# A change to a kernel

A Trainium2 kernel in raw Bass. Each change is traced through the code before it is run; then its result is given, and at the end why.

## The inputs

The reference program's inputs, by name, type and shape:

~~~text
x: float32 [2, 1024, 256]
ctx_1024: float32 [2, 154, 256]
mask_BxSxS2_ik1: int32 [2, 1024, 154]
g_xattn: float32 [1]
g_ffn: float32 [1]
L0_xattn_Wq: float32 [256, 256]
L0_xattn_bq: float32 [256]
L0_xattn_Wk: float32 [256, 256]
L0_xattn_bk: float32 [256]
L0_xattn_Wv: float32 [256, 256]
L0_xattn_bv: float32 [256]
L0_ffn_Wfc_s: float32 [256, 1024]
L0_ffn_bfc_s: float32 [1024]
L0_ffn_Wproj_s: float32 [1024, 256]
L0_ffn_bproj_s: float32 [256]
L0_ffn_Wr: float32 [256, 8]
L0_ffn_Wfc: float32 [8, 256, 1024]
L0_ffn_bfc: float32 [8, 1024]
L0_ffn_Wproj: float32 [8, 1024, 256]
L0_ffn_bproj: float32 [8, 256]
~~~

## The kernel

This version passes the check below. Parts that the changes do not touch are left out, as marked.

~~~python
from contextlib import ExitStack
import concourse.bass as bass
from concourse import mybir
FP32 = mybir.dt.float32
FP32R = mybir.dt.float32r
INT32 = mybir.dt.int32
ALU = mybir.AluOpType
ACT = mybir.ActivationFunctionType
AX = mybir.AxisListType
P = 128
B, T, D = 2, 1024, 256
KV = 154
H, HD = 16, 16
NE = 8
TILES = B * T // P
GT = 2
GROUPS = TILES // GT
GN = GT * P
KC = D // P
HALVES = H * HD // P
HH = H // HALVES
HW = HH * KV
HEADS = [(0, 3), (3, 3), (6, 2)]
NCH = -(-HW // P)
CHROWS = [min(P, HW - P * c) for c in range(NCH)]
CHUNKS = [(0, 4), (4, 4), (8, 2)]
STEPS = HALVES * GT
NB = len(HEADS)
UNITS = STEPS * NB
# ... lines 30 to 37 stand in the diff
KVR = KV - P
MASKED = 1e30
HID = 4 * D
HC = HID // P
PAIRS = HC // 2
# ... lines 43 to 57 left out
def build(nc, x, ctx_kv, mask, g_xattn, g_ffn, wq, bq, wk, bk, wv, bv,
          wfc_s, bfc_s, wproj_s, bproj_s, wr, wfc, bfc, wproj, bproj, out):
    ctx = ExitStack()
    with ctx:
        def sb(name, shape, dt=FP32):
            return ctx.enter_context(nc.sbuf_tensor(name, shape, dt))
        def ps(name):
            return ctx.enter_context(nc.psum_tensor(name, [P, 512], FP32))
        def sem(name):
# ... lines 67 to 73 stand in the diff
        gate_x = sb("gate_x", [P, 1])
        tg_x = sb("tg_x", [P, 1])
        wr_raw = sb("wr_raw", [P, KC, NE])
        bq_neg = sb("bq_neg", [P, HALVES])
        wr_parts = sb("wr_parts", [P, KC, 2, NE], FP32R)
        ident = sb("ident", [P, P])
        ident_r = sb("ident_r", [P, P], FP32R)
        zeros = sb("zeros", [P, D])
        head_rows = sb("head_rows", [P, HH])
        neg_half = sb("neg_half", [P, GT])
        negmax = sb("negmax", [P, 2, GT, HALVES, HH])
        psums = sb("psums", [P, 2, GT, HALVES, HH])
# ... lines 86 to 106 left out
        y1 = xr = sb("rows", [P, BT, D])
        y1t_hi = xt_hi = sb("rows_turned_hi", [P, KC, BN], FP32R)
        y1t_lo = xt_lo = sb("rows_turned_lo", [P, KC, BN], FP32R)
        b1_now = sb("b1_now", [P, 2, HC])
        attention = ExitStack()
        def att_sb(name, shape, dt=FP32):
# ... lines 113 to 119 stand in the diff
        wq_hi = att_sb("wq_hi", [P, KC, D], FP32R)
        wq_lo = att_sb("wq_lo", [P, KC, D], FP32R)
        k_hi = att_sb("k_hi", [P, HALVES, B, KV], FP32R)
        k_lo = att_sb("k_lo", [P, HALVES, B, KV], FP32R)
# ... lines 124 to 133 stand in the diff
        w3 = tmp("w3", [P, 3, KC, D])
        ctx_a = tmp("ctx_a", [P, B, D])
        ctx_b = tmp("ctx_b", [KVR, B, D])
        mask_i = tmp("mask_i", [P, TILES, KV], INT32)
        wk_t = tmp("wk_t", [P, KC, D])
        wv_t = tmp("wv_t", [P, KC, D])
        ctx_t = tmp("ctx_t", [P, KC, B, KV])
        k_t = tmp("k_t", [P, HALVES, B, KV])
        early.close()
        y2 = att_sb("y2", [P, GT, D])
        y2t_hi = att_sb("y2t_hi", [P, KC, GN], FP32R)
        y2t_lo = att_sb("y2t_lo", [P, KC, GN], FP32R)
        ot = att_sb("ot", [P, HALVES, GN])
# ... lines 147 to 154 stand in the diff
        top = sb("top", [P, TILES, NE])
        top_i = sb("top_i", [P, TILES, NE], mybir.dt.uint32)
        top_f = sb("top_f", [P, TOPK, TILES])
        chosen = sb("chosen", [P, TOPK, TILES, NE])
        pj_hi, pj_lo = [sb("pj_hi_0", [P, HC, D], FP32R)], [sb("pj_lo_0", [P, HC, D], FP32R)]
# ... lines 160 to 164 left out
        both = sb("both", [P, TILES, NE])
# ... lines 166 to 198 left out
        t_bank = [ps(f"turned_{i}") for i in range(T_BANKS)]
        pv_bank, misc_bank = ps("products_pv"), ps("misc")
        ld_w = sem("ld_w")
        ld_c = sem("ld_c")
        ld_x = sem("ld_x")
        ld_m = sem("ld_m")
        ld_small = sem("ld_small")
        ld_v = [sem("ld_v_0"), sem("ld_v_1")]
        ld_x_next = sem("ld_x_next")
# ... lines 208 to 214 stand in the diff
        wq_ready = sem("wq_ready")
        wkv_ready = sem("wkv_ready")
        ctx_ready = sem("ctx_ready")
# ... lines 218 to 225 stand in the diff
        veps_ready = sem("veps_ready")
        rstd_ready = sem("rstd_ready")
        y1_ready = sem("y1_ready")
        y2_ready = sem("y2_ready")
        s_full = sem("s_full")
# ... lines 231 to 238 stand in the diff
        q_his = sem("q_his")
        q_first = sem("q_first")
        m_free = sem("m_free")
        ot_done = sem("ot_done")
        dv = sem("dv")
# ... lines 244 to 262 left out
        x_in = sem("x_in")
# ... lines 264 to 277 left out
        x_bank, y_bank, h_bank = t_bank[0], (pv_bank, t_bank[1]), (*s_bank, t_bank[2])
        M_ALL = 5 * GROUPS
        def m_base(g, before):
            return (2, 4, g * 5 - 3)[before]
        def hi_base(g, before):
            return (1, 2, g * 2 - 1)[before]
        def unit(v):
            n, i = divmod(v % UNITS, NB)
            return (n, i) + divmod(n, GT)
        def rows(c0, m):
            if CHROWS[c0 + m - 1] == CHROWS[c0]:
                return [(CHROWS[c0], c0, c0 + m)]
            return [(CHROWS[c0], c0, c0 + m - 1), (CHROWS[c0 + m - 1], c0 + m - 1, c0 + m)]
# ... lines 291 to 294 left out
        def _(sp):
            with nc.allow_non_contiguous_dma(reason="small columns"):
                for i, w in enumerate((wq, wk, wv)):
                    sp.dma_start(w3[:, i], w.rearrange("(o p) i -> p o i", p=P)).then_inc(ld_w, 16)
                sp.dma_start(ctx_a[:, :, :], ctx_kv[:, 0:P, :].rearrange("b p d -> p b d")).then_inc(ld_c, 16)
                sp.dma_start(ctx_b[:, :, :], ctx_kv[:, P:KV, :].rearrange("b p d -> p b d")).then_inc(ld_c, 16)
                sp.dma_start(X[:, 0:GT], x[0, 0:GN].rearrange("(t p) d -> p t d", p=P)).then_inc(ld_x, 16)
                sp.dma_start(bq_col[:, :], bq.rearrange("(o p) -> p o", p=P)).then_inc(ld_small, 16)
                sp.dma_start(bk_col[:, :], bk.rearrange("(o p) -> p o", p=P)).then_inc(ld_small, 16)
                sp.dma_start(bv_row[:, :], bv.rearrange("(a n) -> a n", a=1).to_broadcast([P, D])).then_inc(ld_small, 16)
                sp.dma_start(gate_x[:, :], g_xattn.rearrange("(a n) -> a n", a=1).to_broadcast([P, 1])).then_inc(ld_small, 16)
                sp.dma_start(wr_raw[:, :, :], wr.rearrange("(k p) e -> p k e", p=P)).then_inc(ld_small, 16)
                sp.dma_start(gate_f[:, :], g_ffn.rearrange("(a n) -> a n", a=1).to_broadcast([P, 1])).then_inc(ld_small, 16)
                sp.dma_start(b1_rows[0:NE * HC, :], bfc.rearrange("e (c p) -> (e c) p", p=P)).then_inc(ld_b1, 16)
# ... lines 309 to 325 stand in the diff
                for g in range(1, GROUPS):
# ... lines 327 to 337 stand in the diff
                        sp.dma_start(x_rows[bass.ds(g * GN, GN), :].rearrange("(t p) d -> p t d", p=P), y2[:, :, :]).then_inc(rows_stored, 16)
                for hf in range(HALVES):
                    load_v(0, hf)
                zero_v(1)
                blocks_of_v(1)
                sp.dma_start(b2_all[:, 0:NE, :], bproj.rearrange("(a e) n -> a e n", a=1).to_broadcast([P, NE, D])).then_inc(ld_b2, 16)
                sp.dma_start(b2_all[:, NE, :], bproj_s.rearrange("(a n) -> a n", a=1).to_broadcast([P, D])).then_inc(ld_b2, 16)
                store_y2(0, BG - 1)
                for hf in range(HALVES):
                    sp.wait_ge(pv_done, (BG - 1) * 2 + hf + 3)
# ... lines 348 to 354 left out
                def load_x(rows, r):
                    sp.dma_start(xr[:, :, :], rows[bass.ds(r, BN), :].rearrange("(t p) d -> p t d", p=P)).then_inc(x_in, 16)
                def expert(t):
                    return sp.value_load(block_e[0:1, bass.ds(t, 1)], min_val=0, max_val=NE - 1)
# ... lines 359 to 362 left out
                store_y2(BG - 1, GROUPS - 2)
                sp.wait_ge(rows_stored, 16 * (GROUPS - 1))
                load_x(x_rows, 0)
                store_y2(GROUPS - 2, GROUPS - 1)
                sp.wait_ge(xt_full, 1)
                load_x(x_rows, BN)
                store_y2(GROUPS - 1, GROUPS)
                sp.wait_ge(rows_stored, 16 * GROUPS + 16)
# ... lines 371 to 375 left out
                load_pj(1, wproj[bass.ds(e, 1)])
                load_fc(1, wfc[bass.ds(e, 1)])
                e = expert(1)
                sp.wait_ge(pj_ready, PAIRS)
                load_pj(0, wproj[bass.ds(e, 1)])
                sp.wait_ge(fc_ready, PAIRS)
                load_fc(0, wfc[bass.ds(e, 1)])
# ... lines 383 to 388 left out
                def routed(t):
                    def weights():
                        e = expert(t)
                        return wproj[bass.ds(e, 1)], wfc[bass.ds(e, 1)]
# ... lines 393 to 404 left out
                for j, (t0, t1) in enumerate(OUT_PARTS):
                    for k in range(TOPK):
                        sp.dma_start(zg[k][:, t0:t1, :], z_of[k, :, t0:t1]).then_inc(z_in[j], 16)
                for q, (t0, t1) in enumerate(OUT_PARTS):
# ... lines 409 to 412 left out
        def _(pool):
            nc.gpsimd.memset(zeros[:, :], 0.0).then_inc(consts, 1)
            nc.gpsimd.memset(ident[:, :], 0.0).then_inc(c_pool, 1)
            nc.gpsimd.memset(head_rows[:, :], 1.0).then_inc(c_pool, 1)
# ... lines 417 to 423 stand in the diff
            pool.sem_inc(rows_stored, 16)
            pool.sem_inc(h_act, PAIRS)
            pool.sem_inc(h_ready, PAIRS)
            pool.sem_inc(y_evac, BT)
            pool.sem_inc(y_full, 1)
# ... lines 429 to 431 left out
            nc.gpsimd.affine_select(out=head_rows[:, :], in_=head_rows[:, :], compare_op=ALU.is_ge, fill=0.0,
                                    base=0, pattern=[[-HD, HH]], channel_multiplier=1).then_inc(c_pool, 1)
            pool.wait_ge(c_pool, 4)
            nc.gpsimd.affine_select(out=head_rows[:, :], in_=head_rows[:, :], compare_op=ALU.is_ge, fill=0.0,
                                    base=HD - 1, pattern=[[HD, HH]], channel_multiplier=-1).then_inc(consts, 1)
# ... lines 437 to 451 left out
            for n, (b, hf) in enumerate(low_later):
# ... lines 453 to 455 left out
                nc.gpsimd.tensor_tensor(kb[:, b, 1, hf, :].rearrange("p (h k) -> p h k", k=KV),
                                        k_lo[:, hf, b:b + 1, :].bitcast(FP32).to_broadcast([P, HH, KV]),
                                        head_rows[:, :].unsqueeze(2).to_broadcast([P, HH, KV]), ALU.mult).then_inc(kb_ready[b][hf], 1)
            with pool.Fori(len(low_later), 2 * GROUPS) as n:
                power(n)
            def set_biases(par, e, first=False):
                if not first:
                    nc.gpsimd.tensor_copy(b1_now[:, par, :], b1_t[:, bass.ds(e * HC, HC)])
                nc.gpsimd.tensor_copy(b2_now[:, par, :], b2_all[:, bass.ds(e, 1), :]).then_inc(biases_set, 1)
# ... lines 465 to 469 left out
            def gather_x(t):
                pool.wait_ge(xt_full, t + FIRST)
                for i in range(BT):
                    nc.gpsimd.indirect_dma_start(out=xr[:, i, :], out_offset=None, in_=x_rows,
                                                 in_offset=bass.IndirectOffsetOnAxis(ap=src_row[:, BT * t + i:BT * t + i + 1], axis=0),
                                                 bounds_check=TILES * P - 1, oob_is_err=False).then_inc(xr_in, 16)
            def scatter_z(t, par):
                for i in range(BT):
                    nc.gpsimd.indirect_dma_start(out=z_rows, out_offset=bass.IndirectOffsetOnAxis(ap=dst_row[:, BT * t + i:BT * t + i + 1], axis=0),
# ... lines 479 to 483 left out
            pool.wait_ge(rows_stored, 16 * GROUPS + 16)
# ... lines 485 to 499 left out
        def _(pe):
            mm = nc.tensor.matmul
# ... lines 502 to 509 left out
            for k in range(KC):
                bank = (t_bank[2], t_bank[0])[k]
                for b in range(B):
                    nc.tensor.transpose(bank[:, b * KV:b * KV + P], ctx_a[:, b, k * P:(k + 1) * P], ident[:, :])
                    last = nc.tensor.transpose(bank[:, b * KV + P:(b + 1) * KV], ctx_b[:, b, k * P:(k + 1) * P], ident[0:KVR, 0:KVR])
# ... lines 515 to 521 left out
            def q_product(use):
                pe.wait_ge(m_free, use + 1)
                for hf in range(HALVES):
                    for k in range(KC):
                        for i, (w, y) in enumerate(((wq_hi, y1t_hi), (wq_lo, y1t_hi), (wq_hi, y1t_lo))):
                            last = mm(misc_bank[:, hf * GN:(hf + 1) * GN], w[:, k, hf * P:(hf + 1) * P], y[:, k, :],
# ... lines 528 to 533 left out
            for hf in range(HALVES):
                bank = (t_bank[1], pv_bank)[hf]
                for k in range(KC):
                    last = mm(bank[:, 0:B * KV], wk_t[:, k, hf * P:(hf + 1) * P], ctx_t[:, k].rearrange("p b k -> p (b k)"),
# ... lines 538 to 542 left out
            for bank, r0, n in ((t_bank[0], 0, P), (t_bank[1], P, KVR)):
                for b in range(B):
                    for k in range(KC):
                        last = mm(bank[0:n, b * D:(b + 1) * D], ctx_t[:, k, b, r0:r0 + n], wv_t[:, k, :], start=k == 0, stop=k == KC - 1)
                last.then_inc(prep_full, 1)
            pe.wait_ge(ld_b1, 32)
            nc.tensor.transpose(pv_bank[:, 0:(NE + 1) * HC], b1_rows[:, :], ident[0:(NE + 1) * HC, 0:(NE + 1) * HC]).then_inc(b1_full, 1)
            def scores(g, b, par, u):
# ... lines 551 to 553 left out
                pe.wait_ge(s_free, g * UNITS + u + 1)
                out = s_bank[u % S_BANKS][:, 0:nh * KV]
                cols = slice(h0 * KV, (h0 + nh) * KV)
                kh = kb[:, bass.ds(b, 1), 0, hf, cols]
                kl = kb[:, bass.ds(b, 1), 1, hf, cols]
                mm(out, qh, kh, start=True, stop=False)
                mm(out, qh, kl, start=False, stop=False)
                mm(out, ql, kh, start=False, stop=False)
                mm(out, ident_r[:, :], mask_big[:, bass.ds(g * GT + j, 1), :].to_broadcast([P, nh, KV]), start=False, stop=True)\
                    .then_inc(s_full, 1)
            def turn(g, v):
# ... lines 565 to 587 stand in the diff
                for hf in range(HALVES):
                    for j in range(GT):
                        last = nc.tensor.transpose(misc_bank[:, j * D + hf * P:j * D + (hf + 1) * P], ot[:, hf, j * P:(j + 1) * P], ident[:, :])
                last.then_inc(m_full, 1)
            def router_logits(use):
                pe.wait_ge(m_free, use + 1)
                for j in range(GT):
                    for k in range(KC):
                        for i, y in enumerate((y2t_hi, y2t_lo)):
                            last = mm(misc_bank[:, j * 2 * NE:(j + 1) * 2 * NE], y[:, k, j * P:(j + 1) * P],
                                      wr_parts[:, k].rearrange("p a e -> p (a e)"), start=k == 0 and i == 0, stop=k == KC - 1 and i == 1)
                last.then_inc(m_full, 1)
            def body(g, b, b_before, par, before, more):
                base = m_base(g, before)
                pe.wait_ge(q_first, g + 1)
                for u in range(UNITS):
                    if u == UNITS // 2 and not before:
                        pe.wait_ge(kb_ready[0][1], 2)
                    if u == UNITS // 2 and before < 2:
                        pe.wait_ge(m_free, base + 1)
                    if u == Q_UNIT and more:
                        q_product(base)
                    scores(g, b, par, u)
                    if u == 1 and before == 2:
                        pe.wait_ge(y2_ready, g - 1)
                        y_turned(base, y2)
# ... lines 614 to 625 stand in the diff
                        base += 1
                    if u == 10 and before:
                        out_turned(g, base)
                        base += 1
                    if u == LATE_T and not before:
# ... lines 631 to 639 stand in the diff
            body(1, 0, 0, 1, 1, True)
            for hf in range(HALVES):
                pe.wait_ge(kb_ready[1][hf], 2)
            with pe.Fori(1, GROUPS // 2 - 1) as i:
                body(i * 2, (i * 2) // BG, (i * 2 - 1) // BG, 0, 2, True)
                body(i * 2 + 1, (i * 2 + 1) // BG, (i * 2) // BG, 1, 2, True)
            body(GROUPS - 2, B - 1, B - 1, 0, 2, True)
            body(GROUPS - 1, B - 1, B - 1, 1, 2, False)
# ... lines 648 to 660 left out
            def first_layer(n, load, pairs):
                pe.wait_ge(xt_ready, n + 1)
                for p in pairs:
                    pe.wait_ge(fc_ready, load * PAIRS + p + 1)
                    pe.wait_ge(h_act, n * PAIRS + p + 1)
                    for c in (0, 1):
                        hid = slice((2 * p + c) * P, (2 * p + c + 1) * P)
                        for k in range(KC):
                            for i, (w, xx) in enumerate(((fc_hi, xt_hi), (fc_lo, xt_hi), (fc_hi, xt_lo))):
                                last = mm(h_bank[p][:, c * BN:(c + 1) * BN], w[:, k, hid], xx[:, k, :],
                                          start=k == 0 and i == 0, stop=k == KC - 1 and i == 2)
                    last.then_inc(h_full, 1)
            def second_layer(n, load, slot, tiles):
                for i in tiles:
                    pe.wait_ge(y_evac, n * BT + i + 1)
                    for c in range(HC):
# ... lines 677 to 679 left out
                        for j, (h, w) in enumerate(((ht_hi, pj_hi), (ht_hi, pj_lo), (ht_lo, pj_hi))):
                            last = mm(y_bank[i][:, 0:D], h[:, c, i * P:(i + 1) * P], w[slot][:, c, :], start=c == 0 and j == 0, stop=c == HC - 1 and j == 2)
                    last.then_inc(y_full, 1)
            def block_of(n, load, slot, next_x):
                first_layer(n, load, range(PAIRS))
# ... lines 685 to 699 stand in the diff
            first_layer(0, 0, range(PAIRS // 2, PAIRS))
            turn_x(1, "first")
            pe.wait_ge(y2_ready, GROUPS)
            y_turned(M_ALL - 2, y2)
            second_layer(0, 0, 0, (0,))
            router_logits(M_ALL - 1)
            def counts():
                pe.wait_ge(counts_in, 1)
                mm(misc_bank[:, 0:P], before_p[:, :], both[:, :, :].rearrange("p t e -> p (t e)"), start=True, stop=True)
                mm(misc_bank[:, P:2 * P], ones[:, :], both[:, :, :].rearrange("p t e -> p (t e)"), start=True, stop=True)\
# ... lines 710 to 715 left out
            def slot_table():
                pe.wait_ge(table_in, 1)
                for k in range(TOPK):
                    for t in range(TILES):
                        last = mm(misc_bank[:, 0:QS], row_hot[:, k, t, :], col_hot[:, k, t, :],
# ... lines 721 to 734 left out
        def _(act):
            A = nc.scalar.activation
            act.wait_ge(ld_small, 16 * 6)
            A(tg_x[:, :], gate_x[:, :], ACT.Tanh).then_inc(tanh_ready, 1)
            A(tg_f[:, :], gate_f[:, :], ACT.Tanh).then_inc(tanh_ready, 1)
            def hi_of(out, use):
                act.wait_ge(m_full, use + 1)
                A(out, misc_bank[:, :], ACT.Copy).then_inc(m_hi, 1)
            def q_hi_of(use, par):
                act.wait_ge(m_full, use + 1)
                for hf in range(HALVES):
                    last = A(q_hi[:, par, hf, :], misc_bank[:, hf * GN:(hf + 1) * GN], ACT.Identity, bias=bq_neg[:, hf:hf + 1])
                last.then_inc(q_his, 1)
            def kb_low(b, hf):
                for h in range(HH):
                    last = A(kb[:, b, 1, hf, h * KV:(h + 1) * KV], k_lo[:, hf, b, :], ACT.Copy, scale=head_rows[:, h:h + 1])
                last.then_inc(kb_ready[b][hf], 1)
            def exps(g, par, u):
                n, i, hf, j = unit(u)
                h0, nh = HEADS[i]
                if i == 0:
                    act.wait_ge(t_full, g * UNITS + u + 1)
                act.wait_ge(s_max, g * UNITS + u + 1)
                for h in range(h0, h0 + nh):
# ... lines 759 to 774 stand in the diff
            def fc_high(p, slot, arrivals):
                act.wait_ge(fc_in[slot], arrivals * 16)
                cols = slice(p * 2 * P, (p + 1) * 2 * P)
                A(fc_hi[:, :, cols], raw_fc[slot][:, :, cols], ACT.Copy).then_inc(fc_his, 1)
# ... lines 779 to 789 stand in the diff
                    if u == 9 and before == 1:
                        act.wait_ge(vx_in[1], VX_WRITES)
                    if u == 9 and before:
                        out_copied(g)
                        base += 1
# ... lines 795 to 797 left out
                    if shared_fc and u in FC_UNITS:
                        fc_high(u - FC_UNITS[0], 0, 1)
                    if u == 1 and before == 2:
                        hi_of(y2t_hi[:, :, :], base)
                        base += 2
# ... lines 803 to 812 stand in the diff
            act.wait_ge(prep_full, 4)
            A(ctx_t[:, 0], t_bank[2][:, 0:B * KV], ACT.Copy).then_inc(ctx_ready, 1)
            hi_of(y1t_hi[:, :, :], 0)
            act.wait_ge(k_ready, 1)
            A(k_hi[:, :, :, :], k_t[:, :, :, :], ACT.Copy).then_inc(k_hi_ready, 1)
# ... lines 818 to 823 left out
            with act.Fori(1, GROUPS // 2 - 1) as i:
                body(i * 2, 0, 2, True)
                body(i * 2 + 1, 1, 2, True)
            body(GROUPS - 2, 0, 2, True, True)
            body(GROUPS - 1, 1, 2, False)
            def split_x(n):
                act.wait_ge(xt_full, n + 1)
                A(xt_hi[:, :, :], x_bank[:, :].rearrange("p (k n) -> p k n", k=KC), ACT.Copy).then_inc(xt_his, 1)
            def hidden(n, par, p, biases):
# ... lines 833 to 836 left out
                for c in (0, 1):
                    last = A(h_f[:, p, c, :], h_bank[p][:, c * BN:(c + 1) * BN], ACT.Gelu_apprx_tanh,
                             bias=b1_now[:, par, 2 * p + c:2 * p + c + 1])
                last.then_inc(h_act, 1)
            def block_of(n, par, biases, following=None, next_x=True):
# ... lines 842 to 848 left out
                        pj_high(p + 2, *following)
                if next_x:
                    split_x(n + 1)
                if following:
# ... lines 853 to 859 stand in the diff
                pj_high(p, 0, 1)
            out_copied(GROUPS)
            for p in range(PAIRS):
                hidden(0, 0, p, None)
# ... lines 864 to 874 left out
        def _(dve):
# ... lines 876 to 891 left out
            def norm(tile, n, out, ready):
                dve.wait_ge(rstd_ready, n)
                for j in range(GT):
                    last = V.tensor_scalar(out[:, j, :], tile(j), mv[:, j, 0:1], rstd[:, j:j + 1],
                                           ALU.subtract, ALU.mult)
                last.then_inc(ready, 1)
            def lo_of(out, hi, n):
                dve.wait_ge(m_hi, n)
                V.tensor_tensor(out, misc_bank[:, :], hi.bitcast(FP32), ALU.subtract).then_inc(m_free, 1)
            def q_lo_of(g, par):
                dve.wait_ge(q_his, g + 1)
                for hf in range(HALVES):
                    last = V.scalar_tensor_tensor(q_lo[:, par, hf, :], misc_bank[:, hf * GN:(hf + 1) * GN], bq_neg[:, hf:hf + 1],
                                                  q_hi[:, par, hf, :].bitcast(FP32), ALU.add, ALU.subtract)
# ... lines 906 to 908 left out
            def kb_high(b, hf):
                V.tensor_tensor(kb[:, b, 0, hf, :].rearrange("p (h k) -> p h k", k=KV),
                                k_hi[:, hf, b:b + 1, :].bitcast(FP32).to_broadcast([P, HH, KV]),
                                head_rows[:, :].unsqueeze(2).to_broadcast([P, HH, KV]), ALU.mult).then_inc(kb_ready[b][hf], 1)
            def maxima(g, par, u):
                n, i, hf, j = unit(u)
                h0, nh = HEADS[i]
# ... lines 916 to 931 stand in the diff
                keep = some[:, :].unsqueeze(2).to_broadcast([P, GT, H])
                link(V.tensor_tensor(rden_all, psums[:, par].rearrange("p t a h -> p t (a h)"), keep, ALU.mult))
                link(V.reciprocal(rden_all, rden_all))
                link(V.tensor_tensor(rden_all, rden_all, keep, ALU.mult))
            def group_out(g, use):
                dve.wait_ge(m_full, use + 1)
                V.tensor_tensor(att[:, :, :].rearrange("p t (h d) -> p t h d", d=HD),
                                misc_bank[:, :].rearrange("p (t h d) -> p t h d", t=GT, d=HD),
                                rden_all.unsqueeze(3).to_broadcast([P, GT, H, HD]), ALU.mult).then_inc(m_free, 1)
                dve.wait_ge(m_free, use + 2)
                xg = X[:, bass.ds(g * GT, GT), :]
                link(V.scalar_tensor_tensor(xg, att[:, :, :], tg_x[:, 0:1], xg, ALU.mult, ALU.add))
            def tiles_of(g):
                return lambda j: X[:, bass.ds(g * GT + j, 1), :]
# ... lines 946 to 948 left out
            def fc_low(p, load, slot):
                cols = slice(p * 2 * P, (p + 1) * 2 * P)
                dve.wait_ge(fc_his, load * PAIRS + p + 1)
                V.tensor_tensor(fc_lo[:, :, cols], raw_fc[slot][:, :, cols], fc_hi[:, :, cols].bitcast(FP32), ALU.subtract)\
                 .then_inc(fc_ready, 1)
            def body(g, par, before, more, shared_fc=False):
                base, hi = m_base(g, before), hi_base(g, before)
                for u in range(UNITS):
# ... lines 957 to 959 left out
                    if u == 0 and before == 2:
                        second_norm(g - 2, g * 2)
                    if u == 2 and before == 2:
                        lo_of(y2t_lo[:, :, :], y2t_hi[:, :, :], hi + 1)
                        hi += 1
                    if u == 5 and before == 2:
                        logits_of(g - 2, base + 1)
                        base += 2
                    if u == 3 and before == 1:
                        dve.wait_ge(ld_x_rest, 16 * (GROUPS - 2))
                    if u == 10 and before == 1:
                        dve.wait_ge(tanh_ready, 1)
                        dve.wait_ge(vx_in[1], VX_WRITES)
                    if u == (3 if before else 4) and more:
                        norm_stats(tiles_of(g + 1))
                    if u == 5 and more:
                        norm(tiles_of(g + 1), g * 2 + 1 if before else 2, y1, y1_ready)
                    if u == 7 and before:
                        denominators(1 - par)
                    if u == 8 and more:
                        lo_of(y1t_lo[:, :, :], y1t_hi[:, :, :], hi + 1)
                        base += 1
                        hi += 1
                    if u == 10 and before:
                        group_out(g - 1, base)
# ... lines 985 to 991 stand in the diff
                        norm_stats(tiles_of(g - 1))
            def logits_of(g, use):
                dve.wait_ge(m_full, use + 1)
                sums = misc_bank[:, 0:GT * 2 * NE].rearrange("p (t a e) -> p t e a", t=GT, a=2)
                V.tensor_reduce(logits[:, bass.ds(g * GT, GT), :], sums, axis=AX.X, op=ALU.add).then_inc(m_free, 1)
# ... lines 997 to 1005 left out
            V.scalar_tensor_tensor(wq_lo[:, :, :], s_bank[0][:, :], SQ, wq_hi[:, :, :].bitcast(FP32), ALU.mult, ALU.subtract).then_inc(wq_ready, 1)
            dve.wait_ge(prep_full, 5)
            V.tensor_copy(ctx_t[:, 1], t_bank[0][:, 0:B * KV]).then_inc(ctx_ready, 1)
# ... lines 1009 to 1011 left out
            for hf, bank in enumerate((t_bank[1], pv_bank)):
                dve.wait_ge(prep_full, 6 + hf)
                last = V.tensor_scalar(k_t[:, hf], bank[:, 0:B * KV].rearrange("p (b k) -> p b k", b=B), bk_col[:, hf:hf + 1], None, ALU.add)
            last.then_inc(k_ready, 1)
            dve.wait_ge(k_hi_ready, 1)
            V.tensor_tensor(k_lo[:, :, :, :], k_t[:, :, :, :], k_hi[:, :, :, :].bitcast(FP32), ALU.subtract).then_inc(k_ready, 1)
# ... lines 1018 to 1020 left out
            def work_ahead(u):
                if u == 0:
                    for i, (f, bank, r) in enumerate(((v_f, t_bank[0], P), (vr_f, t_bank[1], KVR))):
                        dve.wait_ge(prep_full, 8 + i)
                        for b in range(B):
# ... lines 1026 to 1034 stand in the diff
                    dve.wait_ge(b1_full, 1)
                    link(V.tensor_copy(b1_t[:, :], pv_bank[:, 0:(NE + 1) * HC]))
                    for par in range(2):
                        V.tensor_copy(b1_now[:, par, :], b1_t[:, NE * HC:])
                    kb_high(0, 1)
                if u == 3:
                    dve.wait_ge(ld_x_next, 16)
                if u in (6, 9):
                    kb_high(1, (u - 6) // 3)
# ... lines 1044 to 1050 left out
            with dve.Fori(1, GROUPS // 2 - 1) as i:
# ... lines 1052 to 1055 left out
            at(GROUPS - 2)
            body(GROUPS - 2, 0, 2, True, True)
            body(GROUPS - 1, 1, 2, False)
            def pj_low(p, load, slot):
                dve.wait_ge(pj_his, load * PAIRS + p + 1)
                chunks = slice(2 * p, 2 * p + 2)
                V.tensor_tensor(pj_lo[slot][:, chunks, :], raw_pj[slot][:, chunks, :], pj_hi[slot][:, chunks, :].bitcast(FP32), ALU.subtract)\
                 .then_inc(pj_ready, 1)
            def split_x(n):
                dve.wait_ge(xt_his, n + 1)
                V.tensor_tensor(xt_lo[:, :, :], x_bank[:, :].rearrange("p (k n) -> p k n", k=KC), xt_hi[:, :, :].bitcast(FP32),
                                ALU.subtract).then_inc(xt_ready, 1)
            def hidden(n, p, between=None):
                pair = slice(2 * p, 2 * p + 2)
# ... lines 1070 to 1077 left out
                V.tensor_tensor(ht_lo[:, pair, :], h_f[:, p], ht_hi[:, pair, :].bitcast(FP32), ALU.subtract).then_inc(h_ready, 1)
# ... lines 1079 to 1121 left out
            def choices():
                link(best(TILES - GT, TILES))
                V.tensor_tensor(gap[:, :], top[:, :, 1], top[:, :, 0], ALU.subtract).then_inc(gap_ready, 1)
                link(V.tensor_copy(top_f[:, :, :], top_i[:, :, 0:TOPK].rearrange("p t k -> p k t")))
                for k in range(TOPK):
                    last = V.tensor_tensor(chosen[:, k], top_f[:, k, :].unsqueeze(2).to_broadcast([P, TILES, NE]),
                                           iota_e[:, :].unsqueeze(1).to_broadcast([P, TILES, NE]), ALU.is_equal)
                link(last)
                V.tensor_tensor(both[:, :, :], chosen[:, 0], chosen[:, 1], ALU.add).then_inc(counts_in, 1)
            def places():
# ... lines 1132 to 1143 left out
                link(V.tensor_tensor(over[:, :, :], a[:, TILES, :].unsqueeze(2).to_broadcast([P, NE, NE]),
                                     thresholds[:, :].unsqueeze(1).to_broadcast([P, NE, NE]), ALU.is_gt))
                link(V.tensor_reduce(blocks_of[:, :], over[:, :, :], axis=AX.X, op=ALU.add))
                link(V.tensor_tensor(over[:, :, :], before_e[:, :, :], blocks_of[:, :].unsqueeze(1).to_broadcast([P, NE, NE]), ALU.mult))
# ... lines 1148 to 1151 left out
                link(V.tensor_tensor(slot[:, :, :], slot[:, :, :], thresholds[:, :].unsqueeze(1).to_broadcast([P, TILES, NE]), ALU.add))
# ... lines 1153 to 1159 left out
                link(V.tensor_tensor(passed[:, :, :], end[:, :].unsqueeze(1).to_broadcast([P, BLOCKS, NE]),
                                     iota_b[:, :].unsqueeze(2).to_broadcast([P, BLOCKS, NE]), ALU.is_le))
                link(V.tensor_reduce(block_f[:, :], passed[:, :, :], axis=AX.X, op=ALU.add))
                V.tensor_scalar(block_e[:, :], block_f[:, :], float(NE - 1), None, ALU.min).then_inc(blocks_ready, 1)
            def rows_hot(k):
                return V.tensor_tensor(row_hot[:, k], pos_r[:, k, :].unsqueeze(2).to_broadcast([P, TILES, P]),
                                       iota_r[:, :].unsqueeze(1).to_broadcast([P, TILES, P]), ALU.is_equal)
            def first_hot():
                dve.wait_ge(c_pool, 15)
                for k in range(TOPK):
                    last = V.tensor_tensor(col_hot[:, k], pos_q[:, k, :].unsqueeze(2).to_broadcast([P, TILES, QS]),
                                           iota_q[:, :].unsqueeze(1).to_broadcast([P, TILES, QS]), ALU.is_equal)
                link(last)
                for k in range(TOPK):
                    V.tensor_tensor(col_hot[:, k], col_hot[:, k].bitcast(FP32),
                                    from_end[:, k, :].unsqueeze(2).to_broadcast([P, TILES, QS]), ALU.mult)
# ... lines 1176 to 1187 left out
                dve.wait_ge(e_gap_ready, 1)
                link(V.tensor_scalar(gap[:, :], e_gap[:, :], 1.0, None, ALU.add))
                link(V.reciprocal(gap[:, :], gap[:, :]))
                link(V.tensor_scalar(gates[:, 0, :], gap[:, :], tg_f[:, 0:1], None, ALU.mult))
                link(V.tensor_tensor(gates[:, 1, :], gates[:, 0, :], e_gap[:, :], ALU.mult))
# ... lines 1193 to 1199 stand in the diff
            for p in range(PAIRS):
                pj_low(p, 0, 0)
            logits_of(GROUPS - 2, M_ALL - 4)
            dve.wait_ge(m_free, M_ALL - 2)
            best(0, TILES - GT)
            group_out(GROUPS - 1, M_ALL - 3)
            norm_stats(tiles_of(GROUPS - 1))
            hidden(0, 0)
            second_norm(GROUPS - 1, 2 * GROUPS)
            for p in range(1, PAIRS):
                hidden(0, p)
            lo_of(y2t_lo[:, :, :], y2t_hi[:, :, :], 2 * GROUPS)
# ... lines 1212 to 1214 left out
            logits_of(GROUPS - 1, M_ALL - 1)
# ... lines 1216 to 1226 left out
            links = sum(count)
# ... lines 1228 to 1258 left out
_OUTS = [((B, T, D), 'float32')]
def kernel(**inputs):
# ... lines 1261 to 1266 left out
    for name in _INS:
        a = _np.ascontiguousarray(inputs[name])
        arrays[f"in_{name}_dram"] = a
        args.append(nc.dram_tensor(f"in_{name}_dram", a.shape, _mybir.dt.from_np(a.dtype), kind="ExternalInput").ap())
    for i, (shape, dtype) in enumerate(_OUTS):
        dt = _mybir.dt.from_np(_np.dtype(dtype))
        args.append(nc.dram_tensor(f"out_{i}_dram", shape, dt, kind="ExternalOutput").ap())
# ... lines 1274 to 1276 left out
~~~

## The check

Each version is built for the chip and then run in the instruction-level simulator with its race detector on. The run must end, and the outputs must be finite and agree with the reference within bounds. A version can fail by a data race, a semaphore race, a deadlock, NaN or inf, wrong values, a read of memory that it has not written, or a refusal by the build. The simulator fills memory that was never written with NaN and refuses most reads of bytes that still belong to an earlier tile.

## Change 1, to the kernel above

~~~diff
--- before.py
+++ after.py
@@ -30,8 +30,10 @@
 BG = T // GN
 LATE_T = 3
 LATE_LO = 4
-PV_FIRST = {0: (4, 7), 2: (7, 10)}
-PV_SECOND = {6: (0, 4), 7: (4, 7), 8: (7, 10)}
+PV_ROUNDS = [[(0, 0), (1, 2), (2, 4), (3, 7)], [(0, 1), (1, 3), (2, 5), (3, 8)], [(0, 2), (1, 4), (2, 6), (3, 9)], [(2, 7)]]
+PV_PARTS = [sum(p == t for r in PV_ROUNDS for p, _ in r) for t in range(4)]
+PV_FIRST, PV_SECOND = 11, 5
+DVE_BANK = 1
 Q_UNIT = UNITS - 1
 FC_UNITS = (2, 3, 4, 5)
 S_BANKS, T_BANKS = 3, 3
@@ -67,7 +69,7 @@
             return ctx.enter_context(nc.semaphore(name))
         x_rows = nc.dram_tensor("x_rows", [TILES * P, D], FP32, kind="Internal").ap()
         z_rows = nc.dram_tensor("z_rows", [PAIRS_TK, D], FP32, kind="Internal").ap()
-        vx = [nc.dram_tensor(f"v_blocks_{n}", [B, HALVES, NCH * P, P], FP32, kind="Internal").ap() for n in ("hi", "lo")]
+        vx = nc.dram_tensor("v_blocks", [B, HALVES, NCH * P, P], FP32, kind="Internal").ap()
         X = sb("X", [P, TILES, D])
         bq_col = sb("bq_col", [P, HALVES])
         bk_col = sb("bk_col", [P, HALVES])
@@ -113,7 +115,7 @@
             return attention.enter_context(nc.sbuf_tensor(name, shape, dt))
         kb = att_sb("kb", [P, B, 2, HALVES, HW], FP32R)
         mask_big = att_sb("mask_big", [P, TILES, KV], FP32R)
-        vs = [att_sb(f"vs_{n}", [P, HALVES, NCH, P], FP32R) for n in ("hi", "lo")]
+        vs = att_sb("vs", [P, HALVES, NCH, P])
         q_hi = att_sb("q_hi", [P, 2, HALVES, GN], FP32R)
         q_lo = att_sb("q_lo", [P, 2, HALVES, GN], FP32R)
         prob = att_sb("prob", [P, STEPS, HW])
@@ -124,10 +126,6 @@
         early = ExitStack()
         def tmp(name, shape, dt=FP32):
             return early.enter_context(nc.sbuf_tensor(name, shape, dt))
-        v_hi = tmp("v_hi", [P, B, D], FP32R)
-        v_lo = tmp("v_lo", [P, B, D], FP32R)
-        vr_hi = tmp("vr_hi", [KVR, B, D], FP32R)
-        vr_lo = tmp("vr_lo", [KVR, B, D], FP32R)
         v_f = tmp("v_f", [P, B, D])
         vr_f = tmp("vr_f", [KVR, B, D])
         bv_row = tmp("bv_row", [P, D])
@@ -147,8 +145,7 @@
         rden = att_sb("rden", [P, GT, HALVES, HH])
         some = att_sb("some", [P, GT])
         att = att_sb("att", [P, GT, D])
-        pt_hi = att_sb("pt_hi", [P, HALVES, NCH, GN], FP32R)
-        pt_lo = att_sb("pt_lo", [P, HALVES, NCH, GN], FP32R)
+        pt = att_sb("pt", [P, HALVES, NCH, GN])
         attention.close()
         fc_hi = sb("fc_hi", [P, KC, HID], FP32R)
         fc_lo = sb("fc_lo", [P, KC, HID], FP32R)
@@ -208,7 +205,7 @@
         ld_x_rest = sem("ld_x_rest")
         vx_zero = [sem("vx_zero_0"), sem("vx_zero_1")]
         vx_in = [sem("vx_in_0"), sem("vx_in_1")]
-        VX_WRITES = 16 * 4 * HALVES
+        VX_WRITES = 16 * 2 * HALVES
         consts = sem("consts")
         c_pool = sem("c_pool")
         prep_full = sem("prep_full")
@@ -218,8 +215,6 @@
         k_ready = sem("k_ready")
         k_hi_ready = sem("k_hi_ready")
         v_added = sem("v_added")
-        v_hi_ready = sem("v_hi_ready")
-        v_ready = sem("v_ready")
         mask_ready = sem("mask_ready")
         kb_ready = [[sem(f"kb_ready_{b}{hf}") for hf in range(HALVES)] for b in range(B)]
         tanh_ready = sem("tanh_ready")
@@ -231,8 +226,7 @@
         s_max = sem("s_max")
         s_free = sem("s_free")
         t_full = sem("t_full")
-        t_hi = sem("t_hi")
-        t_free = sem("t_free")
+        t_free = [sem(f"t_free_{i}") for i in range(T_BANKS)]
         pv_done = sem("pv_done")
         m_full = sem("m_full")
         m_hi = sem("m_hi")
@@ -309,17 +303,15 @@
                 sp.dma_start(b1_rows[NE * HC:(NE + 1) * HC, :], bfc_s.rearrange("(c p) -> c p", p=P)).then_inc(ld_b1, 16)
                 sp.dma_start(mask_i[:, :, :], mask.rearrange("b (t p) k -> p (b t) k", p=P)).then_inc(ld_m, 16)
                 def zero_v(b):
-                    for t in vx:
-                        for h in range(HALVES):
-                            sp.dma_start(t[b, h].rearrange("(p c a) f -> p c (a f)", p=P, a=D // P),
-                                         zeros[:, :].unsqueeze(1).to_broadcast([P, NCH * P // D, D])).then_inc(vx_zero[b], 16)
+                    for h in range(HALVES):
+                        sp.dma_start(vx[b, h].rearrange("(p c a) f -> p c (a f)", p=P, a=D // P),
+                                     zeros[:, :].unsqueeze(1).to_broadcast([P, NCH * P // D, D])).then_inc(vx_zero[b], 16)
                 def blocks_of_v(b):
-                    sp.wait_ge(vx_zero[b], 16 * 2 * HALVES)
-                    for t, va, vb in zip(vx, (v_hi, v_lo), (vr_hi, vr_lo)):
-                        for hf in range(HALVES):
-                            for src, r0, n in ((va, 0, P), (vb, P, KVR)):
-                                dst = bass.AP(t.tensor, t[b, hf].offset + r0 * P, [[P, n], [KV * P + HD, HH], [1, HD]])
-                                sp.dma_start(dst, src[:, b, hf * P:(hf + 1) * P].rearrange("p (h f) -> p h f", h=HH).bitcast(FP32)).then_inc(vx_in[b], 16)
+                    sp.wait_ge(vx_zero[b], 16 * HALVES)
+                    for hf in range(HALVES):
+                        for src, r0, n in ((v_f, 0, P), (vr_f, P, KVR)):
+                            dst = bass.AP(vx.tensor, vx[b, hf].offset + r0 * P, [[P, n], [KV * P + HD, HH], [1, HD]])
+                            sp.dma_start(dst, src[:, b, hf * P:(hf + 1) * P].rearrange("p (h f) -> p h f", h=HH)).then_inc(vx_in[b], 16)
                     sp.wait_ge(vx_in[b], VX_WRITES)
                 sp.wait_ge(consts, 1)
                 zero_v(0)
@@ -327,11 +319,10 @@
                     b, t0 = g * GN // T, g * GN % T
                     sp.dma_start(X[:, g * GT:(g + 1) * GT],
                                  x[b, t0:t0 + GN].rearrange("(t p) d -> p t d", p=P)).then_inc(ld_x_next if g == 1 else ld_x_rest, 16)
-                sp.wait_ge(v_ready, 2)
+                sp.wait_ge(v_added, 2)
                 blocks_of_v(0)
                 def load_v(b, hf):
-                    for n in range(2):
-                        sp.dma_start(vs[n][:, hf].bitcast(FP32), vx[n][b, hf].rearrange("(c p) f -> p c f", p=P)).then_inc(ld_v[hf], 16)
+                    sp.dma_start(vs[:, hf], vx[b, hf].rearrange("(c p) f -> p c f", p=P)).then_inc(ld_v[hf], 16)
                 def store_y2(g0, g1):
                     with sp.Fori(g0, g1) as g:
                         sp.wait_ge(y2_ready, g + 1)
@@ -417,7 +408,8 @@
             nc.gpsimd.memset(neg_half[:, :], -0.5).then_inc(c_pool, 1)
             pool.sem_inc(s_free, S_BANKS)
             pool.sem_inc(t_full, UNITS - NB + 1)
-            pool.sem_inc(t_free, T_BANKS)
+            for i in range(T_BANKS):
+                pool.sem_inc(t_free[i], 1)
             pool.sem_inc(pv_done, 2)
             pool.sem_inc(m_free, 1)
             pool.sem_inc(ot_done, 1)
@@ -565,23 +557,24 @@
                 n, i, hf, j = unit(v)
                 c0, m = CHUNKS[i]
                 pe.wait_ge(s_free, g * UNITS + v + (2 if i < NB - 1 else 1) + S_BANKS)
-                pe.wait_ge(t_free, g * UNITS + v + 1)
+                pe.wait_ge(t_free[i], g * STEPS + (v - i) // NB + 1)
                 for c in range(c0, c0 + m):
                     r = CHROWS[c]
                     last = nc.tensor.transpose(t_bank[v % T_BANKS][0:r, (c - c0) * P:(c - c0 + 1) * P],
                                                prob[:, n, c * P:c * P + r], ident[:, :])
                 last.then_inc(t_full, 1)
-            def pv(hf, c0, c1):
-                for c in range(c0, c1):
-                    r = CHROWS[c]
-                    for i, (v, p) in enumerate(((vs[0], pt_hi), (vs[1], pt_hi), (vs[0], pt_lo))):
-                        last = mm(pv_bank[:, hf * GN:(hf + 1) * GN], v[0:r, hf, c, :], p[0:r, hf, c, :],
-                                  start=c == 0 and i == 0, stop=c == NCH - 1 and i == 2)
-                if c1 == NCH:
-                    last.then_inc(pv_done, 1)
-            def pv_inputs(b, hf, turned):
-                pe.wait_ge(ld_v[hf], b * 32 + 32)
-                pe.wait_ge(t_free, turned + T_BANKS)
+            def pv(b, hf, steps):
+                pe.wait_ge(ld_v[hf], b * 16 + 16)
+                for i in range(T_BANKS):
+                    pe.wait_ge(t_free[i], steps + 1)
+                seen = [0] * len(PV_PARTS)
+                for r in PV_ROUNDS:
+                    for t, c in r:
+                        k = CHROWS[c]
+                        last = mm(pv_bank[t * 32:(t + 1) * 32, hf * GN:(hf + 1) * GN], vs[0:k, hf, c, t * 32:(t + 1) * 32], pt[0:k, hf, c, :],
+                                  start=seen[t] == 0, stop=seen[t] == PV_PARTS[t] - 1)
+                        seen[t] += 1
+                last.then_inc(pv_done, 1)
             def out_turned(g, use):
                 pe.wait_ge(ot_done, g + 1)
                 pe.wait_ge(m_free, use + 1)
@@ -614,12 +607,8 @@
                     if u == 3 and before == 2:
                         router_logits(base + 1)
                         base += 2
-                    if u in PV_FIRST and before:
-                        pv(0, *PV_FIRST[u])
-                    if u in PV_SECOND and before:
-                        if PV_SECOND[u][0] == 0:
-                            pv_inputs(b_before, 1, g * UNITS)
-                        pv(1, *PV_SECOND[u])
+                    if u == PV_SECOND and before:
+                        pv(b_before, 1, g * STEPS)
                     if u == 6 and more:
                         pe.wait_ge(y1_ready, g + 2)
                         y_turned(base, y1)
@@ -631,9 +620,9 @@
                         pe.wait_ge(v_added, 2)
                     if u >= LATE_T or before:
                         turn(g, u - LATE_T)
-                pe.wait_ge(ot_done, g + 1)
-                pv_inputs(b, 0, g * UNITS + UNITS // 2)
-                pv(0, 0, PV_FIRST[0][0])
+                    if u == PV_FIRST:
+                        pe.wait_ge(ot_done, g + 1)
+                        pv(b, 0, g * STEPS + STEPS // 2)
             pe.wait_ge(kb_ready[0][0], 2)
             pe.wait_ge(mask_ready, 1)
             body(0, 0, 0, 0, 0, True)
@@ -685,15 +674,12 @@
                 if next_x:
                     turn_x(n + 1, next_x)
                 second_layer(n, load, slot, range(BT))
-            for u in PV_FIRST:
-                pv(0, *PV_FIRST[u])
             for u in range(LATE_T):
                 turn(GROUPS, u - LATE_T)
             pe.wait_ge(y2_ready, GROUPS - 1)
             y_turned(M_ALL - 5, y2)
-            pv_inputs(B - 1, 1, GROUPS * UNITS)
             turn_x(0, "first")
-            pv(1, 0, NCH)
+            pv(B - 1, 1, GROUPS * STEPS)
             router_logits(M_ALL - 4)
             first_layer(0, 0, range(0, PAIRS // 2))
             out_turned(GROUPS, M_ALL - 3)
@@ -759,16 +745,18 @@
                     last = A(prob[:, n, h * KV:(h + 1) * KV], s_bank[u % S_BANKS][:, (h - h0) * KV:(h - h0 + 1) * KV], ACT.Exp,
                              bias=negmax[:, par, j, hf, h:h + 1], scale=-1.0, accum_out=psums[:, par, j, hf, h:h + 1])
                 last.then_inc(s_free, 1)
-            def turned_hi(g, v):
+            def turned(g, v):
                 n, i, hf, j = unit(v)
+                if i == DVE_BANK:
+                    return
                 c0, m = CHUNKS[i]
                 if j == 0 and i == 0:
                     act.wait_ge(pv_done, g * 2 + hf + 1)
                 act.wait_ge(t_full, g * UNITS + v + 1 + UNITS - NB + 1)
                 for r, a, z in rows(c0, m):
-                    last = A(pt_hi[0:r, hf, a:z, j * P:(j + 1) * P],
+                    last = A(pt[0:r, hf, a:z, j * P:(j + 1) * P],
                              t_bank[v % T_BANKS][0:r, (a - c0) * P:(z - c0) * P].rearrange("p (c q) -> p c q", q=P), ACT.Copy)
-                last.then_inc(t_hi, 1)
+                last.then_inc(t_free[i], 1)
             def out_copied(g):
                 act.wait_ge(pv_done, g * 2 + 2)
                 A(ot[:, :, :], pv_bank[:, :], ACT.Copy).then_inc(ot_done, 1)
@@ -779,11 +767,6 @@
             def pj_high(p, slot, arrivals):
                 act.wait_ge(pj_in[slot], arrivals * 32)
                 A(pj_hi[slot][:, 2 * p:2 * p + 2, :], raw_pj[slot][:, 2 * p:2 * p + 2, :], ACT.Copy).then_inc(pj_his, 1)
-            def work_ahead(u):
-                if u == 1:
-                    for i, (f, h) in enumerate(((v_f, v_hi), (vr_f, vr_hi))):
-                        act.wait_ge(v_added, i + 1)
-                        A(h[:, :, :], f[:, :, :], ACT.Copy).then_inc(v_hi_ready, 1)
             def body(g, par, before, more, shared_fc=False):
                 base = m_base(g, before)
                 for u in range(UNITS):
@@ -803,10 +786,8 @@
                     if u == 7 and more:
                         hi_of(y1t_hi[:, :, :], base)
                         base += 1
-                    if not before:
-                        work_ahead(u)
                     if u >= LATE_T or before:
-                        turned_hi(g, u - LATE_T)
+                        turned(g, u - LATE_T)
             for i, w in ((1, wk_t), (2, wv_t)):
                 act.wait_ge(prep_full, 1 + i)
                 A(w[:, :, :], s_bank[i][:, :], ACT.Copy).then_inc(wkv_ready, 1)
@@ -853,7 +834,7 @@
                     for p in range(PAIRS):
                         fc_high(p, *following)
             for u in range(LATE_T):
-                turned_hi(GROUPS, u - LATE_T)
+                turned(GROUPS, u - LATE_T)
             hi_of(y2t_hi[:, :, :], M_ALL - 5)
             split_x(0)
             for p in range(PAIRS):
@@ -916,16 +897,16 @@
                 dve.wait_ge(s_full, g * UNITS + u + 1)
                 V.tensor_reduce(negmax[:, par, j, hf, h0:h0 + nh], s_bank[u % S_BANKS][:, 0:nh * KV].rearrange("p (h k) -> p h k", k=KV),
                                 axis=AX.X, op=ALU.min).then_inc(s_max, 1)
-            def turned_lo(g, v):
+            def turned(g, v):
                 n, i, hf, j = unit(v)
+                if i != DVE_BANK:
+                    return
                 c0, m = CHUNKS[i]
-                dve.wait_ge(t_hi, g * UNITS + v + 1)
-                for r, a, z in rows(c0, m):
-                    cols = slice(j * P, (j + 1) * P)
-                    last = V.tensor_tensor(pt_lo[0:r, hf, a:z, cols],
-                                           t_bank[v % T_BANKS][0:r, (a - c0) * P:(z - c0) * P].rearrange("p (c q) -> p c q", q=P),
-                                           pt_hi[0:r, hf, a:z, cols].bitcast(FP32), ALU.subtract)
-                last.then_inc(t_free, 1)
+                if j == 0:
+                    dve.wait_ge(pv_done, g * 2 + hf + 1)
+                dve.wait_ge(t_full, g * UNITS + v + 1 + UNITS - NB + 1)
+                V.tensor_copy(pt[:, hf, c0:c0 + m, j * P:(j + 1) * P],
+                              t_bank[v % T_BANKS][:, 0:m * P].rearrange("p (c q) -> p c q", q=P)).then_inc(t_free[i], 1)
             rden_all = rden[:, :, :, :].rearrange("p t a h -> p t (a h)")
             def denominators(par):
                 link(V.tensor_scalar(some[:, :], negmax[:, par, :, 0, 0], MASKED / 10, None, ALU.is_lt))
@@ -985,7 +966,7 @@
                     if not before:
                         work_ahead(u)
                     if u >= LATE_LO or before:
-                        turned_lo(g, u - LATE_LO)
+                        turned(g, u - LATE_LO)
                     if shared_fc and u - 1 in FC_UNITS:
                         fc_low(u - 1 - FC_UNITS[0], 0, 0)
                     if u == 11 and before:
@@ -1026,9 +1007,6 @@
                             last = V.tensor_tensor(f[:, b], bank[0:r, b * D:(b + 1) * D], bv_row[0:r, :], ALU.add)
                         last.then_inc(v_added, 1)
                 if u == 1:
-                    for i, (f, h, l) in enumerate(((v_f, v_hi, v_lo), (vr_f, vr_hi, vr_lo))):
-                        dve.wait_ge(v_hi_ready, i + 1)
-                        V.tensor_tensor(l[:, :, :], f[:, :, :], h[:, :, :].bitcast(FP32), ALU.subtract).then_inc(v_ready, 1)
                     link(V.tensor_copy(wr_parts[:, :, 0, :], wr_raw[:, :, :]))
                     V.tensor_tensor(wr_parts[:, :, 1, :], wr_raw[:, :, :], wr_parts[:, :, 0, :].bitcast(FP32), ALU.subtract)
                 if u == 2:
@@ -1193,7 +1171,7 @@
             dve.wait_ge(c_pool, 12)
             second_norm(GROUPS - 2, 2 * GROUPS - 1)
             for u in range(LATE_LO):
-                turned_lo(GROUPS, u - LATE_LO)
+                turned(GROUPS, u - LATE_LO)
             lo_of(y2t_lo[:, :, :], y2t_hi[:, :, :], 2 * GROUPS - 1)
             split_x(0)
             denominators(1)
~~~

### Trace

1. The hunks in order.
   - Constants: `PV_ROUNDS`, `PV_PARTS`, `PV_FIRST, PV_SECOND = 11, 5`, `DVE_BANK = 1`.
   - DRAM `vx`: one tensor instead of hi and lo.
   - SBUF: `vs` and `pt` become single FP32 tensors; `v_hi`, `v_lo`, `vr_hi`, `vr_lo` go.
   - Semaphores: `VX_WRITES` halves; `v_hi_ready`, `v_ready` and `t_hi` go; `t_free` becomes one semaphore per bank.
   - SP: zeroing, block writes and `load_v` use one tensor, the block writes gated by `v_added`. Pool seeds three `t_free`.
   - PE: `turn` waits on `t_free[i]`; `pv` becomes FP32 in 32-column tiles, called at u=11 and u=5; the tail is reordered around `turn_x(0, "first")`.
   - ACT evacuates banks 0 and 2, DVE bank 1; the splitting of v goes.

2. Does `PV_ROUNDS` cover every nonzero block? Sizes: HW = 1232, NCH = 10, last chunk 80 rows. A 32-column tile holds two heads, so 308 rows. Tile 0 has rows 0–307 (chunks 0–2), tile 1 308–615 (2–4), tile 2 616–923 (4–7), tile 3 924–1231 (7–9). The rounds list exactly these, and `PV_PARTS` is [3, 3, 4, 3]; `start` and `stop` fall on the first and last of each.

3. Are the tile writes legal in one bank? Outputs start at partitions 0, 32, 64, 96, each its own quadrant. The Trainium skill's PSUM page says a first matmul clears bits over the bank and the quadrants it writes, so the four interleaved groups are independent. The hf=1 call clears bits of finished hf=0 columns, whose data stay. Operands are plain FP32, as in the existing `wk_t` product.

4. Semaphore arithmetic of `t_free[i]`. Seed 1, then four increments per group. `turn(g, v)` waits for `g * STEPS + (v - i) // NB + 1`: v=0, g=0 gives 1; v=4 gives 2; v=-3 at g=1 gives 4, which is seed plus n=0..2. The u=11 call waits for 4g+3, both steps of hf 0; the u=5 call waits for 4g+1, all of group g-1. The counts agree.

5. Can the new positions deadlock? At u=5 PE has issued turns through v=1; ACT frees v=-1 at its u=2 and DVE frees v=-2 at its u=2, both fed by scores already issued. At u=11 ACT has handled v=5 by u=8 and DVE v=4 by u=8. `ot_done` g+1 comes from `out_copied(g)` at ACT u=9, which needs `pv_done` 2g+2: seed 2, body 0 u=11 gives 3, body 1 u=5 gives 4. It proceeds.

6. Overwrite of `pt`. ACT waits `g * 2 + hf + 1` at i=0, j=0, and that also covers its i=2 chunks. DVE has its own wait at j=0 for chunks 4–7. For g=1, hf=1 both want 4, reached after `pv(b_before, 1, ...)`. Row 80 of chunk 9 is handled by `rows`, and `pt[0:k, hf, c, :]` reads only 80 rows.

7. Reused early memory. `v_f` now leads the early block, so `y2` lies over `v_f` and `y2t_hi` over `vr_f`. SP reads these until `vx_in[1]` reaches 64 (four DMAs of 16, matching `VX_WRITES`). DVE waits for it in body 1 at u=10, ACT at u=9; both later buffers are first written in body 2. `pt` hf 0 now begins around `w3`, `ctx_a`, `ctx_b`, `mask_i`: the PE reads precede the PE turn that raises `t_full`, and PE has waited on `mask_ready`. The placement of later tensors in lines 160–198 is left out, so their overlap with the shrunken attention area is not decidable here.

8. Removed DVE wait on `v_hi_ready`: did it order anything else, such as `wr_raw`? ACT waits `ld_small` 96 first, and DVE still waits `k_hi_ready` from ACT before `work_ahead`. That chain remains.

9. The removed `pv_inputs` in the tail. Before, PE ran `y_turned(M_ALL - 5, y2)`, then `pv_inputs(B - 1, 1, GROUPS * UNITS)`, then `turn_x(0, "first")`. That call waited for `t_free` at 96+3, meaning every transposed bank had been evacuated. Now `turn_x(0, "first")` comes first and the `t_free` waits come only inside the following `pv(B - 1, 1, GROUPS * STEPS)`.

10. Which bank does `turn_x` write? `x_bank ... = t_bank[0]`, and `split_x` reads all of `x_bank[:, :]`. The last attention use of `t_bank[0]` is `turn(GROUPS, -3)`, written by PE and read by ACT in `turned(GROUPS, -3)` (i=0, so ACT, not DVE), which raises `t_free[0]` to 33. Does another wait bring that read's completion to PE before the rewrite?
    - `turn(GROUPS, -2)` and `turn(GROUPS, -1)` wait on `t_free[1]`, `t_free[2]` for 32, met by their banks' earlier uses, and on `s_free` up to 99, raised by the last `exps`, which ACT issues before `turned(GROUPS, -3)`.
    - `y2_ready` GROUPS-1 comes from DVE's `second_norm(GROUPS - 2, ...)`, ahead of its own tail `turned`.
    - The bank behind `y_turned(M_ALL - 5)` is `misc_bank`; the previous release is `group_out(6)` in body 7.
    - `x_in` comes from `load_x(x_rows, 0)`, gated by `rows_stored` 16*(GROUPS-1), satisfied by earlier groups' stores.
    None follows ACT's read.

11. The body of `turn_x` is left out. It cannot wait on the new `t_free` list without an edited line, and no such edit appears in the diff. `xt_his` and `xt_ready` for block 0 come after its own turn, so they cannot guard it. The printed lines leave the PE write and the ACT read of `t_bank[0]` unordered. The Trainium skill's PSUM page says a TensorE write beside a ScalarE read in one bank and quadrant is a collision, with no hardware arbitration.

12. Other tail banks: `h_bank[3]` is `t_bank[2]` and `y_bank[1]` is `t_bank[1]`; `first_layer` and `second_layer` follow the `pv` that waits on all three `t_free`. Only bank 0 lost its guard.

13. Weighing: column tiles, counts and the `v_f` aliasing hold on the printed lines. The moved `t_free` wait leaves `turn_x(0, "first")` free to overwrite `t_bank[0]` while ACT copies the last transposed probabilities. The forecast is a PSUM data race there; the remaining doubt is a guard in the unseen `turn_x`.

Verdict before the run: it fails with a data race (chance of passing: 23 in 100).

### Result

The version failed with a data race.

~~~text
PsumBankConflict: PSUM bank conflict (core 0): PE WRITE(turned_0) and the earlier Activation READ(turned_0) both use PSUM bank 3, partitions 0-31, and nothing orders them: the earlier instruction is Activation instruction #405 and engine PE is only synchronized with Activation instructions through #404.
Prior Instruction I-4790 : ACT Activation wait:S[t_full]>=104 out=[dt.float32@pt_set+2688:[[5120, 128], [256, 4], [1, 128]]] in=[dt.float32@turned_0_set:[[512, 128], [1, 512]], 0, 1, 0] func=ActivationFunctionType.Copy  update:S[t_free_0]++1
Current Instruction I-2761 :  PE Matmult wait:S[x_in]>=16 out=[dt.float32@turned_0_set:[[512, 128], [1, 128]]] in=[dt.float32@ident_set:[[128, 128], [1, 128]], dt.float32@rows_set:[[512, 128], [1, 128]]] start_tensor_calc=True stop_tensor_calc=True is_transpose=True tile_size=(128, 128) tile_position=(0, 0) 
~~~

## Trying a fix

Steps 9 to 11 found this fault. The PE write to `turned_0` is `turn_x(0, "first")`, waiting only for `x_in` 16. Activation #405 is `turned(GROUPS, -3)`: its `t_full` wait is 96 - 3 + 1 + 12 - 3 + 1 = 104, and its increment brings `t_free_0` to 33.

~~~diff
--- before.py
+++ after.py
@@ -679,4 +679,5 @@
             pe.wait_ge(y2_ready, GROUPS - 1)
             y_turned(M_ALL - 5, y2)
+            pe.wait_ge(t_free[0], GROUPS * STEPS + 1)
             turn_x(0, "first")
             pv(B - 1, 1, GROUPS * STEPS)
~~~

The seed and 32 ACT copies bring `t_free[0]` to exactly 33, so PE now follows the read of #405. That copy needs only `t_full`, raised by an earlier PE turn, so no cycle forms. Banks 1 and 2 are reused after `pv`, which waits for all three. The remaining risk is a second race hidden until now, most likely where left-out later tensors overlie the shrunken attention buffers. Chance of passing: 77 in 100.

The patched version passed the check.

The run confirms the patch: the race is gone and no second fault shows. It was not run on a chip. The patch cures the fault and adds no more order than needed, as it waits for bank 0 alone. All it gives up is the overlap of `turn_x(0, "first")` with the ACT copy, which was the fault. The printed lines show no other place to mend, and the feared overlap of buffers raised no error.

## Why change 1 failed

What decides the case is the order of two engines on one PSUM bank. The Trainium skill's PSUM page says that a TensorE write and a ScalarE read in one bank and quadrant must not meet, and that nothing in the hardware holds one back. Before the change, `pv_inputs(B - 1, 1, GROUPS * UNITS)` stood ahead of `turn_x(0, "first")` and supplied that order.

On a chip, by that page, error 1004 and wrong data for the reader would follow when the two accesses meet; not run.

The trace in hindsight. The verdict before the run was right. Steps 9 to 11 decided it: the moved `t_free` wait, `t_bank[0]` as `x_bank`, and the ACT copy that raises `t_free[0]` to 33. Recounted, 32 for the other two banks, 99 for the highest `s_free` wait and 99 for the old wait all hold.

PE knew ACT only up to `turned(7, 8)`, which raises `t_free[2]` to the 32 that `turn(GROUPS, -1)` waits for; the copy in question comes next.

Step 11 rested on the left-out body of `turn_x`; the message settles it, showing only an `x_in` wait on the transpose. Step 7 left the overlap of later tensors open. The patched version keeps that layout, the column tiles and the per-bank counts, so the check found no fault there; for the chip that settles nothing.

To carry over. When a helper's waits are folded into the work that follows it, check each call site for instructions that stood between the two, and whether they touch memory that those waits protected, in SBUF as well as in PSUM.
